# Level tables for batches after the first: assembled in padded DRAM scratch and loaded whole, with a q-major layout of the `ra`, `rc` and `rb` tiles

A Trainium2 kernel in raw Bass, reviewed for correctness before it was run.

## The reference

~~~python
import numpy as np
import jax
import jax.numpy as jnp
def _softmax(x, axis=-1):
    return jax.nn.softmax(x, axis=axis)
def _gelu(x):
    return jax.nn.gelu(x, approximate=True)
def _silu(x):
    return jax.nn.silu(x)
def _sigmoid(x):
    return jax.nn.sigmoid(x)
def _layernorm(x, axis=-1, eps=1e-05):
    m = jnp.mean(x, axis=axis, keepdims=True)
    v = jnp.var(x, axis=axis, keepdims=True)
    return (x - m) / jnp.sqrt(v + eps)
def _scatter_add(tgt, idx, src, axis=0):
    return tgt.at[idx].add(src)
def _segment_sum(src, seg, n):
    return jax.ops.segment_sum(src, seg, n)
kernel_name = 'mk_seq_preln_d1_jaxref_r8_572a75'
def setup_inputs(seed: int=0):
    np.random.seed(seed)
    _w = jnp.asarray
    def _L0_attn_setup():
        import jax, jax.numpy as jnp
        import numpy as np
        D_MODEL = 128
        H = 8
        S = 128
        HD = 128
        LV = 12
        B = 2
        T = 256
        def _level_structure(t, num_levels):
            idx = np.arange(t)
            d = idx[:, None] - idx[None, :]
            lvl = np.where(d <= 0, 0, np.floor(np.log2(np.maximum(d, 1))).astype(np.int64) + 1)
            lvl = np.minimum(lvl, num_levels - 1)
            mask = d >= 0
            return (jnp.asarray(lvl), jnp.asarray(mask))
        key = jax.random.key(seed)
        ks = jax.random.split(key, 8)
        sd = 1.0 / np.sqrt(D_MODEL)
        return {'x': jax.random.normal(ks[0], (B, T, D_MODEL), jnp.float32), 'Wq': jax.random.normal(ks[1], (H * S, D_MODEL), jnp.float32) * sd, 'Wk': jax.random.normal(ks[2], (H * S, D_MODEL), jnp.float32) * sd, 'Wv': jax.random.normal(ks[3], (H * HD, D_MODEL), jnp.float32) * sd, 'Wg': jax.random.normal(ks[4], (H, D_MODEL), jnp.float32) * sd, 'bg': jnp.zeros((H,), jnp.float32), 'Wdl': jax.random.normal(ks[5], (H * LV, D_MODEL), jnp.float32) * sd, 'Lparam': jnp.ones((H, LV), jnp.float32), 'Wo': jax.random.normal(ks[6], (D_MODEL, H * HD), jnp.float32) / np.sqrt(H * HD), 'ln_g': jnp.ones((D_MODEL,), jnp.float32), 'ln_b': jnp.zeros((D_MODEL,), jnp.float32)}
    _L0_attn_in = _L0_attn_setup()
    def _L0_ffn_setup():
        import jax, jax.numpy as jnp
        import numpy as np
        IN_DIM = 128
        OUT_DIM = 128
        NUM_EXPERTS = 8
        TOP_K = 2
        key = jax.random.key(seed)
        ks = jax.random.split(key, 5)
        s = 1.0 / np.sqrt(IN_DIM)
        x = jax.random.normal(ks[0], (4, 256, IN_DIM), dtype=jnp.float32)
        Wg = jax.random.uniform(ks[1], (IN_DIM, NUM_EXPERTS), jnp.float32, -s, s)
        bg = jnp.zeros((NUM_EXPERTS,), jnp.float32)
        We = jax.random.uniform(ks[2], (NUM_EXPERTS, OUT_DIM, IN_DIM), jnp.float32, -s, s)
        be = jax.random.uniform(ks[3], (NUM_EXPERTS, OUT_DIM), jnp.float32, -s, s)
        return {'x': x, 'Wg': Wg, 'bg': bg, 'We': We, 'be': be}
    _L0_ffn_in = _L0_ffn_setup()
    _d = {'L0_attn_x': _L0_attn_in['x'], 'L0_attn_Wq': _L0_attn_in['Wq'], 'L0_attn_Wk': _L0_attn_in['Wk'], 'L0_attn_Wv': _L0_attn_in['Wv'], 'L0_attn_Wg': _L0_attn_in['Wg'], 'L0_attn_bg': _L0_attn_in['bg'], 'L0_attn_Wdl': _L0_attn_in['Wdl'], 'L0_attn_Lparam': _L0_attn_in['Lparam'], 'L0_attn_Wo': _L0_attn_in['Wo'], 'L0_attn_ln_g': _L0_attn_in['ln_g'], 'L0_attn_ln_b': _L0_attn_in['ln_b'], 'L0_ffn_Wg': _L0_ffn_in['Wg'], 'L0_ffn_bg': _L0_ffn_in['bg'], 'L0_ffn_We': _L0_ffn_in['We'], 'L0_ffn_be': _L0_ffn_in['be']}
    _x0 = _d['L0_attn_x']
    _d['L0_attn_x'] = jax.random.normal(jax.random.fold_in(jax.random.key(seed), 1), (8, 1024, 128), dtype=_x0.dtype)
    del _x0
    return _d
def reference(L0_attn_x, L0_attn_Wq, L0_attn_Wk, L0_attn_Wv, L0_attn_Wg, L0_attn_bg, L0_attn_Wdl, L0_attn_Lparam, L0_attn_Wo, L0_attn_ln_g, L0_attn_ln_b, L0_ffn_Wg, L0_ffn_bg, L0_ffn_We, L0_ffn_be):
    def _L0_attn_ref(x, Wq, Wk, Wv, Wg, bg, Wdl, Lparam, Wo, ln_g, ln_b):
        import jax, jax.numpy as jnp
        import numpy as np
        D_MODEL = 128
        H = 8
        S = 128
        HD = 128
        LV = 12
        B = 2
        T = 256
        def _level_structure(t, num_levels):
            idx = np.arange(t)
            d = idx[:, None] - idx[None, :]
            lvl = np.where(d <= 0, 0, np.floor(np.log2(np.maximum(d, 1))).astype(np.int64) + 1)
            lvl = np.minimum(lvl, num_levels - 1)
            mask = d >= 0
            return (jnp.asarray(lvl), jnp.asarray(mask))
        b, t, _ = x.shape
        q = (x @ Wq.T).reshape(b, t, H, S)
        k = (x @ Wk.T).reshape(b, t, H, S)
        v = (x @ Wv.T).reshape(b, t, H, HD)
        g = -jax.nn.softplus(x @ Wg.T + bg)
        dl = (x @ Wdl.T).reshape(b, t, H, LV)
        lam = jax.nn.softplus(dl + Lparam[None, None])
        G = jnp.cumsum(g, axis=1)
        lvl, mask = _level_structure(t, LV)
        scale = 1.0 / np.sqrt(S)
        scores = jnp.einsum('bthd,bshd->bhts', q, k) * scale
        Gh = G.transpose(0, 2, 1)
        logdecay = Gh[:, :, :, None] - Gh[:, :, None, :]
        logdecay = jnp.where(mask[None, None], logdecay, -jnp.inf)
        decay = jnp.exp(logdecay)
        lvl_oh = jax.nn.one_hot(lvl, LV, dtype=x.dtype)
        lamw = jnp.einsum('bthl,tsl->bhts', lam, lvl_oh)
        A = scores * decay * lamw
        y = jnp.einsum('bhts,bshd->bthd', A, v).reshape(b, t, H * HD)
        out = y @ Wo.T + x
        mu = out.mean(-1, keepdims=True)
        var = out.var(-1, keepdims=True)
        return (out - mu) * jax.lax.rsqrt(var + 1e-05) * ln_g + ln_b
    def _L0_ffn_ref(x, Wg, bg, We, be):
        import jax, jax.numpy as jnp
        import numpy as np
        IN_DIM = 128
        OUT_DIM = 128
        NUM_EXPERTS = 8
        TOP_K = 2
        gate = jax.nn.softmax(x @ Wg + bg, axis=-1)
        topk_vals, topk_idx = jax.lax.top_k(gate, TOP_K)
        onehot = jax.nn.one_hot(topk_idx, NUM_EXPERTS, dtype=gate.dtype)
        gate_sparse = jnp.einsum('bsk,bske->bse', topk_vals, onehot)
        gate_sparse = gate_sparse / jnp.sum(gate_sparse, axis=-1, keepdims=True)
        y = jnp.einsum('bsi,eoi->bseo', x, We) + be[None, None, :, :].transpose(0, 1, 2, 3)
        out = jnp.einsum('bseo,bse->bso', y, gate_sparse)
        return out
    x = L0_attn_x
    x = x + _L0_attn_ref(_layernorm(x, axis=-1), L0_attn_Wq, L0_attn_Wk, L0_attn_Wv, L0_attn_Wg, L0_attn_bg, L0_attn_Wdl, L0_attn_Lparam, L0_attn_Wo, L0_attn_ln_g, L0_attn_ln_b)
    x = x + _L0_ffn_ref(_layernorm(x, axis=-1), L0_ffn_Wg, L0_ffn_bg, L0_ffn_We, L0_ffn_be)
    return x
_drawn_inputs = setup_inputs
def setup_inputs(seed=0):
    import zlib
    import numpy as np
    out = dict(_drawn_inputs(seed))
    spreads = {'L0_attn_bg': (0.0, 0.345),
     'L0_attn_Lparam': (1.0, 0.2),
     'L0_attn_ln_g': (1.0, 0.2),
     'L0_attn_ln_b': (0.0, 0.1),
     'L0_ffn_bg': (0.0, 0.1)}
    factors = {'L0_ffn_be': 2.931}
    for name, (base, spread) in spreads.items():
        noise = np.random.default_rng([zlib.crc32(name.encode()), seed]).standard_normal(out[name].shape)
        drawn = base * np.exp(spread * noise) if base else spread * noise
        out[name] = jnp.asarray(drawn.astype(out[name].dtype))
    for name, factor in factors.items():
        out[name] = (out[name] * factor).astype(out[name].dtype)
    return out
~~~

## The kernel before

This version passed the check below.

Parts that the change does not touch are left out, as marked.

~~~python
from contextlib import ExitStack
import numpy as np
import concourse.bass as bass
from concourse import mybir
P = 128
B, T, D = 8, 1024, 128
H = 8
LV = 12
E = 8
NC = T // P
NH = B * H
NLV = 11
LOW = 8
HIGH = NLV - LOW
ND = 5
FAR = ((3, 9), (ND, 10))
FAR0 = FAR[0][0]
NS = NC - ND
NQ = NS * P
NF = (NC - FAR0) * P
TA = P // (2 * LOW)
NTA = P // TA
TB = 16
NTB = P // TB
KB = 2 * HIGH * TB
HF = P // 2
NLOG = LV * H + H
SCALE = 1.0 / np.sqrt(np.float32(P))
EPS = 1e-5
FLOOR = -60000.0
NEVER, PAIR, BEYOND = -60000.0, 8.0, 3000.0
# ... lines 32 to 35 left out
ALU = mybir.AluOpType
ACT = mybir.ActivationFunctionType
AX = mybir.AxisListType.X
W_AT = [sum(min(ND, NC - k) for k in range(j)) for j in range(NC)]
NT = sum(min(ND, NC - j) for j in range(NC))
BIAS_AT = [sum(NC - k for k in range(d)) for d in range(NC)]
GROUPS = []
for _lo in (0, T // 2):
    for _j in range(NC):
        _a = max(_j * P, _lo)
        _b = min(_lo + T // 2, (_j + ND) * P)
        if _a < _b:
            GROUPS.append((_j, _a, _b))
NG = len(GROUPS)
FIRST_OF = [[_a // (T // 2) for _j, _a, _b in GROUPS].index(f) for f in range(2)]
UNITS = [[(0, 0, 8)], [(1, 1, 7)], [(2, 2, 6)], [(4, 4, 4)]]
NU = len(UNITS)
CONST = {}
_at = 0
for _name, _n in (("ma0", NTA * P), ("ma1", NTA * P), ("mb2", NTB * P), ("mb4", NTB * P),
                  ("ident", P), ("tri", P), ("suf", P), ("first", E), ("off", TA)):
    CONST[_name] = (_at, _at + _n)
    _at += _n
NCONST = _at
NMASK = CONST["ident"][0]
NCST = NCONST
def constants():
    def level(d):
        return np.where(d <= 0, 0, np.floor(np.log2(np.maximum(d, 1))).astype(np.int64) + 1)
    out = np.zeros((P, NCONST), np.float32)
    row = np.arange(P)
    s = np.arange(P)[None, None, :]
    def put(name, a):
        lo, hi = CONST[name]
        a = a.reshape(a.shape[0], -1)
        out[:a.shape[0], lo:hi] = a
    l_a, q_a = (row // 2 % LOW)[:, None, None], (row // (2 * LOW))[:, None, None]
    t_a = np.arange(NTA)[None, :, None] * TA + q_a
    end = np.arange(NTA)[None, :, None] * TA + TA - 1
    at_zero, final, low_part = l_a == 0, q_a == TA - 1, (row % 2)[:, None, None]
    ma0 = ((s <= t_a) & (level(t_a - s) == l_a)).astype(np.float32)
    ma0 += np.where(at_zero & (s > end), np.where(final, 1.0, BEYOND * low_part), 0.0)
    put("ma0", ma0)
    col = np.arange(TA)[None, :]
    off = np.where(q_a[:, 0] > col, NEVER, np.where(col == TA - 1, PAIR - 2 * PAIR * low_part[:, 0], 0.0))
    put("off", off * at_zero[:, 0] * (q_a[:, 0] != col))
    put("ma1", level(P + t_a - s) == l_a + 1)
    rb = np.arange(KB)
    l_b, q_b = (rb // 2 % HIGH + LOW)[:, None, None], (rb // (2 * HIGH))[:, None, None]
    t_b = np.arange(NTB)[None, :, None] * TB + q_b
    for d in (2, 4):
        put(f"mb{d}", level(d * P + t_b - s) == l_b)
    put("ident", row[None, :] == row[:, None])
    put("tri", row[:, None] <= row[None, :])
    put("suf", row[:, None] > row[None, :])
    out[:, CONST["first"][0]:CONST["first"][1]] = E - np.arange(E)
    return out
def program(nc, x, Wq, Wk, Wv, Wg, bg, Wdl, Lparam, Wo, ln_g, ln_b, fWg, fbg, fWe, fbe, masks, table, out):
    m_dram = nc.dram_tensor("m_scratch", [H, P, 2, P], F32, kind="Internal").ap()
    n_dram = nc.dram_tensor("n_scratch", [H // 2, P, 2, 2, P], F32, kind="Internal").ap()
    ea_dram = nc.dram_tensor("ea_scratch", [B, H * (LOW + 1), 2, T], F16, kind="Internal").ap()
    eb_dram = nc.dram_tensor("eb_scratch", [B, H * HIGH, 2, T], F16, kind="Internal").ap()
    ef_dram = nc.dram_tensor("ef_scratch", [B, HIGH * H + H, NF], F32, kind="Internal").ap()
    with ExitStack() as outer:
        def sb(name, shape, dt=F32):
            return outer.enter_context(nc.sbuf_tensor(name, shape, dt))
        cst = sb("cst", [P, NCST - NMASK])
        mask = sb("mask", [P, NMASK], F16)
        rows = sb("rows", [P, NLOG + 2 * P + E])
        wet_hi = sb("wet_hi", [P, E * P], F32R)
        wet_lo = sb("wet_lo", [P, E * P], F32R)
        fwg2 = sb("fwg2", [P, 2 * E], F32R)
        wcat = sb("wcat", [P, NLOG])
        def c(name, rows_=P):
            return cst[0:rows_, CONST[name][0] - NMASK:CONST[name][1] - NMASK]
        def m(name, rows_=P):
            return mask[0:rows_, CONST[name][0]:CONST[name][1]]
        main_stage(nc, x, Wq, Wk, Wv, Wg, bg, Wdl, Lparam, Wo, ln_g, ln_b, fWg, fbg, fWe, fbe, masks, table, out,
                   m_dram, n_dram, ea_dram, eb_dram, ef_dram, cst, mask, m, c, rows,
                   wet_hi, wet_lo, fwg2, wcat)
MEAN_VAR = 6
LAG = 6
NA = LAG + 1
Q_U, NV = 2, 4
FULL = [g for g, (_j, _a, _b) in enumerate(GROUPS) if _b - _a == P]
SPLIT = [g for g in range(NG) if g not in FULL]
X_SLOT = sorted(GROUPS[g][0] for g in FULL)
V_KEYS = [GROUPS[g][0] for g in FULL if GROUPS[g][0] >= NS]
V_SLOT = {j: s for s, j in enumerate(list(range(NS)) + V_KEYS)}
V_FULL_INC = [sum(2 if j < NS else 1 for j in (2 * u, 2 * u + 1) if j in V_SLOT) for u in range(NC // 2)]
BIAS_STEPS = ND + 1
BIAS_STEPS_FAR = NS + 1
SLOTS = H * NG
HALF = T // 2
HC = NC // 2
N_LEV = NLV * H
NA_ROWS = (LOW + 1) * H
NB_AT = 96
NB_END = NB_AT + HIGH * H
NE_ROWS = NB_END + H
HALF_B = TB // 2
LAST_XB = (5, 13)
NGATE = 18
CHAIN_TILE = 6
U_AT = {0: 0, 3: 1, 5: 2, 7: 3}
FAR_AT = {10: 0}
B_AT = {15: 0}
S_AT = {32: 0}
C_OUT = {33: 0}
X_AT = {43: 0}
Q_AT = {5: 0, 21: 1}
V_AT = {11: 0, 23: 1, 40: 2, 46: 3}
Q_OUT = {8: 0, 21: 1}
V_HIGH = {8: 0, 26: 1, 38: 2, 44: 3}
V_LOW = {17: 0, 31: 1, 41: 2, 52: 3}
PE_MORE = {9: [('Y', 0)], 37: [('Y', 1)], 76: [('T', 0)], 85: [('Z', 0)], 96: [('T', 1)], 124: [('X', 0)],
# ... lines 152 to 155 left out
DVE_MORE = {5: [('t_stat', 2)], 16: [('t_stat', 1), ('t_stat', 0), ('t_stat', 3), ('stat1', 1)], 27: [('o', 1)],
# ... lines 157 to 165 left out
ACT_MORE = {11: [('y', 0)], 47: [('y', 1)], 50: [('t_apply', 0)], 58: [('t_apply', 1)], 59: [('t_apply', 3)],
# ... lines 167 to 170 left out
POOL_MORE = {5: [('t_dev', 0)], 44: [('xb', 0)], 52: [('dev1', 0), ('apply1', 1)], 57: [('apply1', 0)],
# ... lines 172 to 174 left out
TOKEN_PIECES = ("T", "Z", "G", "EL")
AUX_KINDS = ("q", "v", "S", "Y", "T", "Z", "X", "L", "G", "EL", "H")
LAST_TAKER = {"Y": (ACT_MORE, "y"), "T": (DVE_MORE, "t_low"), "Z": (DVE_MORE, "z"), "G": (DVE_MORE, "sums"),
# ... lines 178 to 196 left out
FIRST_PIECES = [("C", 0, 0), ("R", 0, 0), ("T", 0, 0), ("T", 0, 1), ("Z", 0, 0), ("Z", 0, 1), ("G", 0, 0),
                ("EL", 0, 0), ("EL", 0, 1), ("q", 0, 0), ("q", 0, 1), ("v", 0, 0), ("v", 0, 1), ("v", 0, 2), ("v", 0, 3),
                ("q", 1, 0), ("q", 1, 1)]
LAST_PIECES = [("Y", B - 1, 0), ("Y", B - 1, 1), ("X", B - 1, 0), ("X", B - 1, 1), ("L", B - 1, 0)]
LAST_SIDE = ((3,), (2, 3))
LAST_CHAIN = 5
AUX_AT = {}
_count, _until = [0, 0], [-1000, -999]
_order = [(p, -99 + _i) for _i, p in enumerate(FIRST_PIECES)]
_order += [p for _n in range(NH) for _g in range(4 * NG) for p in slot_pieces(_n, _g)]
_order += [(p, 4 * NH * NG + _i) for _i, p in enumerate(LAST_PIECES)]
for _p, _at in _order:
    _k = 0 if _until[0] < _until[1] else 1
    AUX_AT[_p] = (len(AUX_AT), _k, _count[_k])
    _count[_k] += 1
    _until[_k] = _at
def main_stage(nc, x, Wq, Wk, Wv, Wg, bg, Wdl, Lparam, Wo, ln_g, ln_b, fWg, fbg, fWe, fbe, masks, table, out,
               m_dram, n_dram, ea_dram, eb_dram, ef_dram, cst, mask, m, c, rows,
               wet_hi, wet_lo, fwg2, wcat):
    with ExitStack() as ctx:
        def sb(name, shape, dt=F32):
            return ctx.enter_context(nc.sbuf_tensor(name, shape, dt))
        def pb(name, shape):
            return ctx.enter_context(nc.psum_tensor(name, shape, F32))
        def sem(name):
            return ctx.enter_context(nc.semaphore(name))
        xt_hi = [sb(f"xt_hi{k}", [P, T], F32R) for k in range(2)]
        xt_lo = [sb(f"xt_lo{k}", [P, T], F32R) for k in range(2)]
        mt = [sb(f"mt{k}", [P, 2, P], F32R) for k in range(2)]
        nt = sb("nt", [P, 2, 2, P], F32R)
        ra = [sb(f"ra{k}", [P, NTA, TA, NC], F16) for k in range(2)]
        rc = [sb(f"rc{k}", [P, NTA, TA, NC], F16) for k in range(2)]
        rb = [sb(f"rb{k}", [KB, NTB, TB, NC], F16) for k in range(2)]
        far = [sb(f"far{k}", [P, NF]) for k in range(2)]
        farther = [sb(f"farther{k}", [P, NF - (FAR[1][0] - FAR0) * P]) for k in range(2)]
        q_hi = [sb(f"q_hi{k}", [P, T], F32R) for k in range(2)]
        q_lo = [sb(f"q_lo{k}", [P, T], F32R) for k in range(2)]
        q_full = [sb(f"q_full{k}", [P, len(FULL), P]) for k in range(2)]
        x_full = [sb(f"x_full{k}", [P, len(FULL), P]) for k in range(2)]
# ... lines 236 to 243 left out
        with nc.sbuf_tensor("a_lo_all", [P, NA * 512], F32R) as a_lo_all:
# ... lines 245 to 275 left out
        yt = late[:, 0, :]
        def first_use(at, n, rows_=P):
            return w_all[0:rows_, at:at + n]
        WD = H * P
# ... lines 280 to 300 left out
        NB = len(last_banks)
# ... lines 302 to 306 left out
        s_m, s_wot, s_wotc, s_n, s_wet = (sem(n) for n in ("s_m", "s_wot", "s_wotc", "s_n", "s_wet"))
        s_hi, s_lo, s_mst, s_nst = (sem(n) for n in ("s_hi", "s_lo", "s_mst", "s_nst"))
        s_cat, s_rows, s_fwg, s_wes, s_wetc = (sem(n) for n in ("s_cat", "s_rows", "s_fwg", "s_wes", "s_wetc"))
        ra_in, rb_in, rc_in, m_in, far_in, farther_in = ([sem(f"{n}{k}") for k in range(2)] for n in (
            "ra_in", "rb_in", "rc_in", "m_in", "far_in", "farther_in"))
        w_far_done, qw_sum, qw_done, c_done, cq_done = (sem(n) for n in ("w_far_done", "qw_sum", "qw_done", "c_done", "cq_done"))
        l_mm, w_done, far_done, zeroed = sem("l_mm"), sem("w_done"), sem("far_done"), sem("zeroed")
        s_mm, a_done, a_hi_done, a_lo_done = sem("s_mm"), sem("a_done"), sem("a_hi_done"), sem("a_lo_done")
        q_full_done, x_full_done = sem("q_full_done"), sem("x_full_done")
        q_hi_done, v_hi_done, v_full_done = sem("q_hi_done"), sem("v_hi_done"), sem("v_full_done")
        o_done, y_done, y_base, ready = sem("o_done"), sem("y_done"), sem("y_base"), sem("ready")
        aux_full, aux_free = sem("aux_full"), [sem(f"aux_free{k}") for k in range(2)]
        t = {k: sem(f"t_{k}") for k in ("x_in st mv ve rs sh xn0 xn1 xt hi abs exp ln lam g lamc sums run run_far bias ek lnl ell el_far el_hi "
                                        "el_lo stored").split()}
        e = {k: sem(f"e_{k}") for k in ("x_in xb st1 mv1 ve1 rs1 r0 r1 x1 st2 mv2 ve2 rs2 ms2 sh2 x20 x21 hi gate gexp gates "
                                        "chain total last h_full h_act h_chain side").split()}
        out_done = [sem(f"out_done{f}") for f in range(2)]
        RA_IN, RB_IN, EL = TA * 16, TB * 16, 5 * 16
        lng = rows[:, NLOG:NLOG + P]
        lnb = rows[:, NLOG + P:NLOG + 2 * P]
        fb = rows[:, NLOG + 2 * P:NLOG + 2 * P + E]
        halves = [slice(f * HC, (f + 1) * HC) for f in range(2)]
        def bank(piece):
            return aux[:, AUX_AT[piece][1], :]
        def freed(piece):
            return aux_free[AUX_AT[piece][1]]
        def wait_full(eng, piece):
            eng.wait_ge(aux_full, AUX_AT[piece][0] + 1)
        def wait_taken(eng, piece):
            eng.wait_ge(freed(piece), AUX_AT[piece][2] + 1)
        def part_of(n, g):
            return n * len(SPLIT) + SPLIT.index(g) + 1
        def v_ring(p):
            r0, r1 = (2 * p) % 3, (2 * p + 1) % 3
            return (slice(r0, r0 + 2), False) if r1 > r0 else (slice(0, 3, 2), True)
        def tiles_of(part):
# ... lines 343 to 347 left out
        def over(row, n, tiles):
            return row[:, None, :].broadcast_to([P, tiles, n])
        def over_experts(col):
            return col[:, :, None].broadcast_to([P, NC, E])
        def permuted(src, r0, r1, q, f):
            return src[r0:r1, :].rearrange("r (q t i) -> r q t i", q=q, i=NC)[:, :, :, f * HC:(f + 1) * HC]
        def per_head(t_):
            return t_.rearrange("p (h c) -> p h c", h=H)
        def store_el_part(eng, b, part):
            src = (elt_hi, elt_lo)[part]
            eng.dma_start(ea_dram[b, :, part], src[0:NA_ROWS, :]).then_inc(t["stored"], 16)
            eng.dma_start(eb_dram[b, :, part], src[NB_AT:NB_END, :]).then_inc(t["stored"], 16)
        def load_low(eng, n, qs, tables, first, landed):
            b, h = divmod(n, H)
            at = h * (LOW + 1) + first
            for q in qs:
                eng.dma_start(tables[n % 2][q * 2 * LOW:(q + 1) * 2 * LOW, :, q, :],
                              ea_dram[b, at:at + LOW, :, q * T // TA:(q + 1) * T // TA]
                              .rearrange("l r (t i) -> (l r) t i", i=NC)).then_inc(landed[n % 2], 16)
        def load_ra(eng, n, qs):
            load_low(eng, n, qs, ra, 0, ra_in)
        def load_rc(eng, n, qs):
            load_low(eng, n, qs, rc, 1, rc_in)
        def load_rb(eng, n, qs):
            b, h = divmod(n, H)
            for q in qs:
                eng.dma_start(rb[n % 2][q * 2 * HIGH:(q + 1) * 2 * HIGH, :, q, :],
                              eb_dram[b, h * HIGH:(h + 1) * HIGH, :, q * T // TB:(q + 1) * T // TB]
                              .rearrange("l r (t i) -> (l r) t i", i=NC)).then_inc(rb_in[n % 2], 16)
        def store_el_far(eng, b):
            eng.dma_start(ef_dram[b], el_far).then_inc(t["stored"], 16)
        def load_far(eng, n):
            b, h = divmod(n, H)
            eng.dma_start(far[n % 2][:, :], ef_dram[b, h * HIGH + FAR[0][1] - LOW, :].partition_broadcast(P)).then_inc(
                far_in[n % 2], 16)
        def load_farther(eng, n):
            b, h = divmod(n, H)
            eng.dma_start(farther[n % 2][:, :], ef_dram[b, HIGH * H + h, NF - NQ:].partition_broadcast(P)).then_inc(
                farther_in[n % 2], 16)
        def token_dst(b, i):
            return x_key[b % 2][:, i, :] if i < NS else tx[:, i, :]
        EL_ROWS = ((0, NA_ROWS, TA), (NB_AT, NB_END, TB))
        def l_region(n, u):
# ... lines 391 to 406 left out
        def pool_mean_var(pool, b, stats, mv, ve, s_st, s_mv, s_ve):
# ... lines 408 to 419 left out
            pool.tensor_tensor(ve[:, :], mv[:, 4, :], mv[:, 5, :], ALU.add).then_inc(s_ve, 2)
        def apply(eng, b, i0, dst, src, rs, sh, s_sh, s_dst):
            eng.wait_ge(s_sh, 2 * b + i0 // HC + 1)
            for i in range(i0, i0 + 2):
                eng.tensor_scalar(dst(i), src[:, i, :], rs[:, i:i + 1], sh[:, i:i + 1],
                                  ALU.mult, ALU.add).then_inc(s_dst, 1)
        def token_apply(eng, b, i0):
            apply(eng, b, i0, lambda i: token_dst(b, i), tx, t_rs, t_sh, t["sh"], t[f"xn{i0 // HC}"])
        def second_apply(eng, b, i0):
            apply(eng, b, i0, lambda i: yx[:, i, :], yn, e_rs2, e_sh2, e["sh2"], e[f"x2{i0 // HC}"])
        with nc.Block() as block:
            @block.sync
            def _(sp):
                def load_x(b):
                    if b:
                        sp.wait_ge(t["stored"], EL * b)
                    sp.dma_start(tx[:, :, :], x[b].rearrange("(i t) c -> t i c", i=NC)).then_inc(t["x_in"], 16)
                def store_el(b):
                    for f in range(2):
                        wait_taken(sp, ("EL", b, f))
                    sp.wait_ge(t["el_lo"], 2 * (b + 1))
                    sp.wait_ge(t["el_far"], 2 * (b + 1))
                    for part in range(2):
                        store_el_part(sp, b, part)
                    store_el_far(sp, b)
                def load_levels(n):
                    if n >= 2:
                        sp.wait_ge(l_mm, NU * (n - 1))
                    sp.wait_ge(t["stored"], EL * (n // H + 1))
                    load_ra(sp, n, range(TA))
                    load_rc(sp, n, range(TA))
                    load_rb(sp, n, range(TB))
                    if n >= 2:
                        sp.wait_ge(far_done, n - 1)
                    load_far(sp, n)
                def load_next_farther(n):
                    sp.wait_ge(cq_done, n - 1)
                    sp.wait_ge(t["stored"], EL * (n // H + 1))
                    load_farther(sp, n)
                def load_last_x():
                    sp.wait_ge(t["stored"], EL * B)
                    sp.wait_ge(e["xb"], 2 * (B - 1))
                    sp.dma_start(tx[:, :, :], x[B - 1].rearrange("(i t) c -> t i c", i=NC)).then_inc(e["x_in"], 16)
                def first_m(n):
                    sp.dma_start(mt[n][:, :, :].bitcast(F32), m_two[:, n, :, :]).then_inc(m_in[n], 16)
                def first_n():
                    for i in range(2):
                        sp.dma_start(nt[:, :, i, :].bitcast(F32), n_two[:, i, :, :].bitcast(F32)).then_inc(n_in, 16)
                def load_m(n):
                    wait_full(sp, ("q", n - 2, 1))
                    sp.dma_start(mt[n % 2][:, :, :].bitcast(F32), m_dram[n % H]).then_inc(m_in[n % 2], 16)
                def load_n(p):
                    if p:
                        wait_taken(sp, ("v", p - 1, NV - 1))
                    swap = v_ring(p)[1]
                    for i in range(2):
                        sp.dma_start(nt[:, :, i, :].bitcast(F32),
                                     n_dram[p % (H // 2), :, :, 1 - i if swap else i, :]).then_inc(n_in, 16)
                def load_residual(b):
                    wait_full(sp, ("Y", b, 1))
# ... lines 480 to 484 left out
                def store_weights(n):
                    if n == 0:
                        sp.dma_start(m_dram.rearrange("h c k n -> c h (k n)"),
                                     m_two[:, :, :, :].rearrange("c h k n -> c h (k n)")).then_inc(s_mst, 16)
                    else:
                        for part in range(2):
                            for i in range(2):
                                sp.dma_start(n_dram[:, :, part, i].rearrange("g c n -> c g n"),
                                             n_two[:, i::2, part, :].bitcast(F32)).then_inc(s_nst, 16)
                load_x(0)
                sp.dma_start(cst[:, :], table).then_inc(s_cst, 16)
                sp.dma_start(per_head(wq), Wq.rearrange("(h e) c -> e h c", h=H)).then_inc(s_qk, 16)
                sp.dma_start(per_head(wk), Wk.rearrange("(h e) c -> e h c", h=H)).then_inc(s_qk, 16)
                sp.dma_start(wo, Wo).then_inc(s_vo, 16)
                sp.dma_start(per_head(wv), Wv.rearrange("(h e) c -> e h c", h=H)).then_inc(s_vo, 16)
                sp.dma_start(per_head(we), fWe.rearrange("e o c -> o e c")).then_inc(s_we, 16)
                sp.dma_start(mask[:, :], masks).then_inc(mask_in, 16)
                sp.wait_ge(s_hi, 1)
                sp.wait_ge(s_lo, 1)
                for n in range(2):
                    first_m(n)
                store_weights(0)
                for f in range(2):
                    wait_taken(sp, ("EL", 0, f))
                sp.wait_ge(t["el_lo"], 2)
                store_el_part(sp, 0, 1)
                sp.wait_ge(s_hi, 2)
                sp.wait_ge(s_lo, 2)
                first_n()
                sp.wait_ge(t["stored"], EL)
                sp.wait_ge(zeroed, 6)
                load_ra(sp, 0, range(TA // 2))
                load_rc(sp, 0, range(TA // 2))
                load_rb(sp, 0, range(HALF_B, TB))
                load_farther(sp, 0)
# ... lines 520 to 532 left out
                for n in range(NH):
                    b, h = divmod(n, H)
                    if h == 0:
                        if b >= 2:
# ... lines 537 to 539 left out
                    if h == 5 and b + 2 < B:
                        load_x(b + 2)
                    if h == 5 and b == B - 1:
                        load_last_x()
                    if h == 6 and b:
                        store_out(b - 1, 0)
                    if n + 3 < NH:
                        load_m(n + 3)
                    if h == 4 and b + 1 < B:
                        store_el(b + 1)
                    if n + 2 < NH:
                        load_next_farther(n + 2)
                    if n + 3 < NH:
# ... lines 553 to 563 left out
            def _(pool):
# ... lines 565 to 586 left out
                def first_apply(b, i0):
                    for i in range(i0, i0 + 2):
                        pool.tensor_scalar(yn[:, i, :], yn[:, i, :], e_mv1[:, 0, i:i + 1], e_rs1[:, i:i + 1],
                                           ALU.add, ALU.mult).then_inc(e["r0"], 1)
                def scale_y(b, f):
                    pool.wait_ge(e["r0"], NC * b + (f + 1) * HC)
                    pool.tensor_tensor(yn[:, halves[f], :], yn[:, halves[f], :], over(lng, P, HC), ALU.mult).then_inc(e["r1"], 1)
                def add_x(b, f):
# ... lines 595 to 663 left out
                pool.memset(mhalf[:, :], -0.5).then_inc(ready, 1)
                for k in range(2):
                    pool.memset(rb[k][:, :, :, :], 0.0).then_inc(zeroed, 1)
                    pool.memset(rc[k][:, :, :, :], 0.0).then_inc(zeroed, 1)
                pool.wait_ge(s_cst, 16)
                for k in range(2):
                    pool.tensor_copy(ra[k][:, :, :, :], c("off")[:, None, :, None].broadcast_to([P, NTA, TA, NC])).then_inc(zeroed, 1)
                pool.wait_ge(ready, 3)
                token_deviation(0)
                for i0 in range(HC, NC, 2):
                    token_apply(pool, 0, i0)
                for n in range(NH):
                    b, h = divmod(n, H)
                    for place in range(4 * NG):
                        if place % 4 == 1 and place // 4 in SPLIT:
# ... lines 679 to 689 left out
            def _(act):
# ... lines 691 to 754 left out
                    act.activation(x_full[b % 2][:, slot:slot + len(keys), :],
                                   bank(("T", b, f)).rearrange("p (i c) -> p i c", c=P)[:, keys[0]:keys[-1] + 1:step, :],
                                   ACT.Copy).then_inc(x_full_done, 1)
                    act.activation(xt_hi[b % 2][:, f * HALF:(f + 1) * HALF], bank(("T", b, f)), ACT.Copy).then_inc(t["hi"], 1)
                def token_abs(b):
                    if b:
                        act.wait_ge(t["stored"], EL * b)
                    for f in range(2):
                        wait_taken(act, ("Z", b, f))
                    act.activation(lz[:, :, :], z[:, :, :], ACT.Abs).then_inc(t["abs"], 1)
                def token_exp(b):
                    act.wait_ge(t["abs"], b + 1)
                    act.activation(lz[:, :, :], lz[:, :, :], ACT.Exp, scale=-1.0).then_inc(t["exp"], 1)
# ... lines 768 to 773 left out
                def level_high(b, f):
                    piece = ("EL", b, f)
                    wait_full(act, piece)
                    at = (f * HC - FAR0) * P
# ... lines 778 to 841 left out
                for at, n, src in ((0, LV * H, Lparam.rearrange("(a h) l -> a (h l)", a=1)),
# ... lines 843 to 845 left out
                                   (NLOG + 2 * P, E, fbg.rearrange("(a h) -> a h", a=1))):
                    act.dma_start(row1[0:1, at:at + n], src).then_inc(s_row, 16)
                act.dma_start(fwg, fWg).then_inc(s_row, 16)
                for f in range(2):
# ... lines 850 to 865 left out
                key_factors(0)
                act.wait_ge(t["stored"], EL)
                act.wait_ge(zeroed, 6)
                load_ra(act, 0, range(TA // 2, TA))
                load_rc(act, 0, range(TA // 2, TA))
# ... lines 871 to 909 left out
            def _(dve):
# ... lines 911 to 956 left out
                def first_v(u):
# ... lines 958 to 962 left out
                    for j, src in ((2 * u, bank(piece)[:, 0:2 * P]), (2 * u + 1, bank(piece)[:, 2 * P:4 * P])):
                        if j in V_KEYS:
                            dve.tensor_copy(v_full[:, r, V_SLOT[j], :], src.rearrange("p (e n) -> p e n", e=2)).then_inc(v_full_done, 1)
                        elif j in V_SLOT:
                            for e_ in range(2):
# ... lines 968 to 984 left out
                def take_o(b, f):
# ... lines 986 to 988 left out
                    dve.tensor_tensor(yt[:, cols], o_ps[:, cols], yt[:, cols], ALU.add).then_inc(y_done, 1)
                def statistics(src, stats, i0, s_st):
                    for i in range(i0, i0 + 2):
                        dve.bn_stats(stats[:, i, :], src[:, i, :]).then_inc(s_st, 1)
                def token_statistics(b, i0):
                    dve.wait_ge(t["x_in"], 16 * (b + 1))
# ... lines 995 to 1005 left out
                def add_biases(b, f):
                    piece = ("Z", b, f)
                    wait_full(dve, piece)
                    dve.tensor_tensor(z[:, halves[f], :], bank(piece)[:, 0:HC * NLOG].rearrange("p (i n) -> p i n", i=HC),
                                      over(rows[:, 0:NLOG], NLOG, HC), ALU.add).then_inc(freed(piece), 1)
                def softplus(b, f):
                    dve.wait_ge(t["ln"], b + 1)
                    dve.scalar_tensor_tensor(z[:, halves[f], :], z[:, halves[f], :], 0.0, lz[:, halves[f], :], ALU.max,
                                             ALU.add).then_inc(t["lam"], 1)
                def guard(b):
                    dve.wait_ge(t["lam"], 2 * (b + 1))
                    dve.tensor_scalar(gd[:, :, :], z[:, :, LV * H:NLOG], -1.0, None, ALU.mult).then_inc(t["g"], 1)
                    dve.tensor_scalar(z[:, :, 0:N_LEV], z[:, :, 0:N_LEV], 1e-19, None, ALU.max).then_inc(t["lamc"], 1)
                by_head = sums[:, :, :, :].rearrange("p k i h -> p k h i")
                def take_sums(b):
# ... lines 1021 to 1025 left out
                    wait_taken(dve, piece)
                    dve.tensor_scalar(bias[k][:, :, 0:NC], by_head[:, 0], -1.0, -FLOOR, ALU.mult, ALU.min).then_inc(t["bias"], 1)
                    dve.tensor_scalar(run[:, :, :], sums[:, 0], FLOOR, None, ALU.max).then_inc(t["run"], 1)
                    dve.tensor_tensor(run_far[:, 0, :], sums[:, 2, NS, :], sums[:, 2, NS + 1, :], ALU.add).then_inc(t["run_far"], 1)
                    for i in range(1, NS):
# ... lines 1031 to 1062 left out
                def low_logs(b, f):
                    piece = ("EL", b, f)
                    for part, (r0, r1, q) in enumerate(EL_ROWS):
                        dve.wait_ge(t["el_hi"], b * 4 + f * 2 + part + 1)
                        dve.tensor_tensor(permuted(elt_lo, r0, r1, q, f),
                                          bank(piece)[r0:r1, :].rearrange("r (i t q) -> r q t i", q=q, i=HC),
                                          permuted(elt_hi, r0, r1, q, f),
                                          ALU.subtract).then_inc(freed(piece) if part else t["el_lo"], 1)
                def first_statistics(b, i0):
                    wait_taken(dve, ("Y", b, i0 // HC))
# ... lines 1073 to 1075 left out
                def last_products(f):
                    for i in range(f * HC, (f + 1) * HC):
                        dve.scalar_tensor_tensor(yn[:, i, :], yn[:, i, :], e_mv1[:, 0, i:i + 1], lng, ALU.add,
                                                 ALU.mult).then_inc(e["r0"], 1)
                def last_sums(f):
                    b = B - 1
                    dve.wait_ge(e["rs1"], upto(b, f))
                    dve.wait_ge(e["xb"], 2 * b + f + 1)
                    for i in range(f * HC, (f + 1) * HC):
                        dve.wait_ge(e["r0"], NC * b + i + 1)
                        last = dve.scalar_tensor_tensor(yn[:, i, :], yn[:, i, :], e_rs1[:, i:i + 1], tx[:, i, :], ALU.mult,
                                                        ALU.add)
# ... lines 1088 to 1159 left out
                def add_up(b, hh):
# ... lines 1161 to 1167 left out
                    for acc, k, need in turns:
# ... lines 1169 to 1175 left out
                        else:
                            ins = dve.scalar_tensor_tensor(acc[:, i, :], bank(piece)[:, k * P:(k + 1) * P],
                                                           gl[0][:, i, ex:ex + 1], acc[:, i, :], ALU.mult, ALU.add)
                        ins.then_inc(freed(piece) if last else e["chain"], 1)
                def more(b, place):
                    for kind, i in DVE_MORE.get(place, ()):
# ... lines 1182 to 1225 left out
                dve.tensor_copy(rows[:, 0:LV * H].rearrange("p (l h) -> p l h", h=H),
                                pr[:, 0:LV * H].rearrange("p (h l) -> p l h", h=H)).then_inc(s_rows, 1)
                dve.tensor_copy(rows[:, LV * H:], pr[:, LV * H:NLOG + 2 * P + E]).then_inc(freed(("R", 0, 0)), 1)
                for i0 in range(0, HC, 2):
                    token_apply(dve, 0, i0)
# ... lines 1231 to 1315 left out
            def _(pe):
                def three(o, a_hi, a_lo, hi, lo):
                    pe.matmul(o, a_hi, hi, start=True, stop=False)
                    pe.matmul(o, a_hi, lo, start=False, stop=False)
                    return pe.matmul(o, a_lo, hi, start=False, stop=True)
                def unit(n, u):
                    k = n % 2
                    if u == 0:
                        pe.wait_ge(ra_in[k], RA_IN * (n // 2 + 1))
                    if u == 1:
                        pe.wait_ge(rc_in[k], RA_IN * (n // 2 + 1))
                    if u == 2:
                        pe.wait_ge(rb_in[k], RB_IN * (n // 2 + 1))
                    if n:
                        pe.wait_ge(w_done, n * NU + u)
                    elif u >= 2:
                        pe.wait_ge(w_done, u - 1)
                    elif u:
                        pe.wait_ge(s_hi, 2)
# ... lines 1335 to 1337 left out
                    def mm(f, o, lhsT, rhs):
                        r = pe.matmul(o, lhsT, rhs, start=not started[f], stop=True, skip_group_check=True)
                        started[f] = True
                        return r
                    for d, i0, cnt in UNITS[u]:
                        l_bank = [l_region(n, u)[:, f, slot * HF:(slot + cnt) * HF].rearrange("p (c i) -> p c i", i=cnt)
                                  for f in range(2)]
                        if d <= 1:
                            for tb in range(NTA):
                                f, at = divmod(tb * TA, HF)
                                last = mm(f, l_bank[f][:, at:at + TA, :], m(f"ma{d}")[:, tb * P:(tb + 1) * P],
                                          (ra, rc)[d][k][:, tb, :, i0:i0 + cnt])
                        if d in (2, 4):
                            for tb in range(NTB):
                                f, at = divmod(tb * TB, HF)
                                last = mm(f, l_bank[f][:, at:at + TB, :], m(f"mb{d}", KB)[:, tb * P:(tb + 1) * P],
                                          rb[k][:, tb, :, i0:i0 + cnt])
                        slot += cnt
                    last.then_inc(l_mm, 1)
                def scores(n, g):
                    j, t0, t1 = GROUPS[g]
                    k, b = n % 2, n // H
                    if n == 0 and g == 0:
# ... lines 1361 to 1366 left out
                    if g in FULL:
                        pe.matmul(s_ps[:, g % 2, 0:P], x_full[b % 2][:, X_SLOT.index(j), :],
                                  q_full[k][:, FULL.index(g), :], start=True, stop=True).then_inc(s_mm, 1)
                        return
                    three(s_ps[:, g % 2, 0:t1 - t0], xt_hi[b % 2][:, keys], xt_lo[b % 2][:, keys],
                          q_hi[k][:, t0:t1], q_lo[k][:, t0:t1]).then_inc(s_mm, 1)
# ... lines 1373 to 1590 left out
                for u in range(Q_U):
                    query(0, u)
                pe.wait_ge(mask_in, 16)
                keep_busy(s_ps[:, 1, :], 7)
                for u in range(2):
# ... lines 1596 to 1632 left out
_INS = ["L0_attn_x", "L0_attn_Wq", "L0_attn_Wk", "L0_attn_Wv", "L0_attn_Wg", "L0_attn_bg", "L0_attn_Wdl",
        "L0_attn_Lparam", "L0_attn_Wo", "L0_attn_ln_g", "L0_attn_ln_b", "L0_ffn_Wg", "L0_ffn_bg", "L0_ffn_We",
        "L0_ffn_be"]
def kernel(**inputs):
# ... lines 1637 to 1640 left out
    for name in _INS:
        arr = np.ascontiguousarray(inputs[name])
        arrays[f"in_{name}"] = arr
        args.append(nc.dram_tensor(f"in_{name}", arr.shape, mybir.dt.from_np(arr.dtype), kind="ExternalInput").ap())
    table = constants()
    arrays["in_masks"] = np.ascontiguousarray(table[:, :NMASK].astype(np.float16))
    args.append(nc.dram_tensor("in_masks", [P, NMASK], F16, kind="ExternalInput").ap())
    arrays["in_table"] = np.ascontiguousarray(table[:, NMASK:])
    args.append(nc.dram_tensor("in_table", [P, NCONST - NMASK], F32, kind="ExternalInput").ap())
    args.append(nc.dram_tensor("out_0", [B, T, D], F32, kind="ExternalOutput").ap())
# ... lines 1651 to 1654 left out
~~~

## The change

The level tables `ra`, `rc` and `rb` are block diagonal and were filled for every head by 32 small DMAs, one per diagonal block. For batches 1 to 7 the change builds each head's complete table in DRAM instead. The constant padding is written once per slot, the diagonal blocks are stored straight from `elt_hi` and `elt_lo` through a skewed view, and each table then arrives in one contiguous DMA. The SBUF tiles are reordered to `[P, TA, NTA, NC]` so that a DRAM row matches a partition row, and batch 0 keeps the old route because its tables are needed early.

~~~diff
--- before.py
+++ after.py
@@ -51,14 +51,17 @@
 UNITS = [[(0, 0, 8)], [(1, 1, 7)], [(2, 2, 6)], [(4, 4, 4)]]
 NU = len(UNITS)
 CONST = {}
 _at = 0
-for _name, _n in (("ma0", NTA * P), ("ma1", NTA * P), ("mb2", NTB * P), ("mb4", NTB * P),
+for _name, _n in (("ma0", NTA * P), ("ma1", NTA * P), ("mb2", NTB * P), ("mb4", NTB * P), ("pad_a", T), ("pad_0", T),
                   ("ident", P), ("tri", P), ("suf", P), ("first", E), ("off", TA)):
     CONST[_name] = (_at, _at + _n)
     _at += _n
 NCONST = _at
 NMASK = CONST["ident"][0]
+NHELD = CONST["pad_a"][0]
+LEN_A = TA * (2 * LOW * T + T // TA)
+LEN_B = TB * (2 * HIGH * T + T // TB)
 NCST = NCONST
 def constants():
     def level(d):
         return np.where(d <= 0, 0, np.floor(np.log2(np.maximum(d, 1))).astype(np.int64) + 1)
@@ -78,8 +81,10 @@
     put("ma0", ma0)
     col = np.arange(TA)[None, :]
     off = np.where(q_a[:, 0] > col, NEVER, np.where(col == TA - 1, PAIR - 2 * PAIR * low_part[:, 0], 0.0))
     put("off", off * at_zero[:, 0] * (q_a[:, 0] != col))
+    pad = off * at_zero[:, 0] * (q_a[:, 0] != col)
+    put("pad_a", np.broadcast_to(pad[:, :, None, None], (P, TA, NTA, NC)))
     put("ma1", level(P + t_a - s) == l_a + 1)
     rb = np.arange(KB)
     l_b, q_b = (rb // 2 % HIGH + LOW)[:, None, None], (rb // (2 * HIGH))[:, None, None]
     t_b = np.arange(NTB)[None, :, None] * TB + q_b
@@ -94,14 +99,16 @@
     m_dram = nc.dram_tensor("m_scratch", [H, P, 2, P], F32, kind="Internal").ap()
     n_dram = nc.dram_tensor("n_scratch", [H // 2, P, 2, 2, P], F32, kind="Internal").ap()
     ea_dram = nc.dram_tensor("ea_scratch", [B, H * (LOW + 1), 2, T], F16, kind="Internal").ap()
     eb_dram = nc.dram_tensor("eb_scratch", [B, H * HIGH, 2, T], F16, kind="Internal").ap()
+    pa_dram, pc_dram = (nc.dram_tensor(n, [2, H, LEN_A], F16, kind="Internal").ap() for n in ("pa_scratch", "pc_scratch"))
+    pb_dram = nc.dram_tensor("pb_scratch", [2, H, LEN_B], F16, kind="Internal").ap()
     ef_dram = nc.dram_tensor("ef_scratch", [B, HIGH * H + H, NF], F32, kind="Internal").ap()
     with ExitStack() as outer:
         def sb(name, shape, dt=F32):
             return outer.enter_context(nc.sbuf_tensor(name, shape, dt))
         cst = sb("cst", [P, NCST - NMASK])
-        mask = sb("mask", [P, NMASK], F16)
+        mask = sb("mask", [P, NHELD], F16)
         rows = sb("rows", [P, NLOG + 2 * P + E])
         wet_hi = sb("wet_hi", [P, E * P], F32R)
         wet_lo = sb("wet_lo", [P, E * P], F32R)
         fwg2 = sb("fwg2", [P, 2 * E], F32R)
@@ -110,9 +117,9 @@
             return cst[0:rows_, CONST[name][0] - NMASK:CONST[name][1] - NMASK]
         def m(name, rows_=P):
             return mask[0:rows_, CONST[name][0]:CONST[name][1]]
         main_stage(nc, x, Wq, Wk, Wv, Wg, bg, Wdl, Lparam, Wo, ln_g, ln_b, fWg, fbg, fWe, fbe, masks, table, out,
-                   m_dram, n_dram, ea_dram, eb_dram, ef_dram, cst, mask, m, c, rows,
+                   m_dram, n_dram, ea_dram, eb_dram, pa_dram, pc_dram, pb_dram, ef_dram, cst, mask, m, c, rows,
                    wet_hi, wet_lo, fwg2, wcat)
 MEAN_VAR = 6
 LAG = 6
 NA = LAG + 1
@@ -210,9 +217,9 @@
     AUX_AT[_p] = (len(AUX_AT), _k, _count[_k])
     _count[_k] += 1
     _until[_k] = _at
 def main_stage(nc, x, Wq, Wk, Wv, Wg, bg, Wdl, Lparam, Wo, ln_g, ln_b, fWg, fbg, fWe, fbe, masks, table, out,
-               m_dram, n_dram, ea_dram, eb_dram, ef_dram, cst, mask, m, c, rows,
+               m_dram, n_dram, ea_dram, eb_dram, pa_dram, pc_dram, pb_dram, ef_dram, cst, mask, m, c, rows,
                wet_hi, wet_lo, fwg2, wcat):
     with ExitStack() as ctx:
         def sb(name, shape, dt=F32):
             return ctx.enter_context(nc.sbuf_tensor(name, shape, dt))
@@ -223,11 +230,11 @@
         xt_hi = [sb(f"xt_hi{k}", [P, T], F32R) for k in range(2)]
         xt_lo = [sb(f"xt_lo{k}", [P, T], F32R) for k in range(2)]
         mt = [sb(f"mt{k}", [P, 2, P], F32R) for k in range(2)]
         nt = sb("nt", [P, 2, 2, P], F32R)
-        ra = [sb(f"ra{k}", [P, NTA, TA, NC], F16) for k in range(2)]
-        rc = [sb(f"rc{k}", [P, NTA, TA, NC], F16) for k in range(2)]
-        rb = [sb(f"rb{k}", [KB, NTB, TB, NC], F16) for k in range(2)]
+        ra = [sb(f"ra{k}", [P, TA, NTA, NC], F16) for k in range(2)]
+        rc = [sb(f"rc{k}", [P, TA, NTA, NC], F16) for k in range(2)]
+        rb = [sb(f"rb{k}", [KB, TB, NTB, NC], F16) for k in range(2)]
         far = [sb(f"far{k}", [P, NF]) for k in range(2)]
         farther = [sb(f"farther{k}", [P, NF - (FAR[1][0] - FAR0) * P]) for k in range(2)]
         q_hi = [sb(f"q_hi{k}", [P, T], F32R) for k in range(2)]
         q_lo = [sb(f"q_lo{k}", [P, T], F32R) for k in range(2)]
@@ -320,9 +327,11 @@
                                         "el_lo stored").split()}
         e = {k: sem(f"e_{k}") for k in ("x_in xb st1 mv1 ve1 rs1 r0 r1 x1 st2 mv2 ve2 rs2 ms2 sh2 x20 x21 hi gate gexp gates "
                                         "chain total last h_full h_act h_chain side").split()}
         out_done = [sem(f"out_done{f}") for f in range(2)]
-        RA_IN, RB_IN, EL = TA * 16, TB * 16, 5 * 16
+        EL, EL_MORE = 5 * 16, (6 * H + 1) * 16
+        PADS = 3 * H * 16
+        padded = sem("padded")
         lng = rows[:, NLOG:NLOG + P]
         lnb = rows[:, NLOG + P:NLOG + 2 * P]
         fb = rows[:, NLOG + 2 * P:NLOG + 2 * P + E]
         halves = [slice(f * HC, (f + 1) * HC) for f in range(2)]
@@ -360,19 +369,40 @@
         def load_low(eng, n, qs, tables, first, landed):
             b, h = divmod(n, H)
             at = h * (LOW + 1) + first
             for q in qs:
-                eng.dma_start(tables[n % 2][q * 2 * LOW:(q + 1) * 2 * LOW, :, q, :],
+                eng.dma_start(tables[n % 2][q * 2 * LOW:(q + 1) * 2 * LOW, q, :, :],
                               ea_dram[b, at:at + LOW, :, q * T // TA:(q + 1) * T // TA]
                               .rearrange("l r (t i) -> (l r) t i", i=NC)).then_inc(landed[n % 2], 16)
+        def stored_upto(b):
+            return EL + EL_MORE * (b - 1) if b else 0
+        def tables_in(n, first):
+            k = n // 2 + 1
+            return 16 * (first * min(k, H // 2) + max(k - H // 2, 0))
+        def pad_tables(eng, b, h):
+            for dram, rows_, name in ((pa_dram, P, "pad_a"), (pc_dram, P, "pad_0"), (pb_dram, KB, "pad_0")):
+                eng.dma_start(dram[b % 2, h, 0:rows_ * T].rearrange("(r x) -> r x", x=T),
+                              masks[0:rows_, CONST[name][0]:CONST[name][1]]).then_inc(padded, 16)
+        def store_tables(eng, b, h):
+            for part, src in enumerate((elt_hi, elt_lo)):
+                for dram, r0, n_l, q in ((pa_dram, h * (LOW + 1), LOW, TA), (pc_dram, h * (LOW + 1) + 1, LOW, TA),
+                                         (pb_dram, NB_AT + h * HIGH, HIGH, TB)):
+                    to = dram[b % 2, h].rearrange("(q x) -> q x", q=q)[:, 0:2 * n_l * T].rearrange(
+                        "q (l r y) -> l r q y", l=n_l, r=2)[:, part, :, 0:T // q]
+                    eng.dma_start(to, src[r0:r0 + n_l, :].rearrange("l (q y) -> l q y", q=q)).then_inc(t["stored"], 16)
+        def load_tables(eng, n):
+            b, h = divmod(n, H)
+            for dram, rows_, to, landed in ((pa_dram, P, ra, ra_in), (pc_dram, P, rc, rc_in), (pb_dram, KB, rb, rb_in)):
+                eng.dma_start(to[n % 2][:, :, :, :].rearrange("p q t i -> p (q t i)"),
+                              dram[b % 2, h, 0:rows_ * T].rearrange("(r x) -> r x", x=T)).then_inc(landed[n % 2], 16)
         def load_ra(eng, n, qs):
             load_low(eng, n, qs, ra, 0, ra_in)
         def load_rc(eng, n, qs):
             load_low(eng, n, qs, rc, 1, rc_in)
         def load_rb(eng, n, qs):
             b, h = divmod(n, H)
             for q in qs:
-                eng.dma_start(rb[n % 2][q * 2 * HIGH:(q + 1) * 2 * HIGH, :, q, :],
+                eng.dma_start(rb[n % 2][q * 2 * HIGH:(q + 1) * 2 * HIGH, q, :, :],
                               eb_dram[b, h * HIGH:(h + 1) * HIGH, :, q * T // TB:(q + 1) * T // TB]
                               .rearrange("l r (t i) -> (l r) t i", i=NC)).then_inc(rb_in[n % 2], 16)
         def store_el_far(eng, b):
             eng.dma_start(ef_dram[b], el_far).then_inc(t["stored"], 16)
@@ -431,34 +461,38 @@
             @block.sync
             def _(sp):
                 def load_x(b):
                     if b:
-                        sp.wait_ge(t["stored"], EL * b)
+                        sp.wait_ge(t["stored"], stored_upto(b))
                     sp.dma_start(tx[:, :, :], x[b].rearrange("(i t) c -> t i c", i=NC)).then_inc(t["x_in"], 16)
                 def store_el(b):
                     for f in range(2):
                         wait_taken(sp, ("EL", b, f))
                     sp.wait_ge(t["el_lo"], 2 * (b + 1))
                     sp.wait_ge(t["el_far"], 2 * (b + 1))
-                    for part in range(2):
-                        store_el_part(sp, b, part)
+                    sp.wait_ge(padded, PADS * min(b, 2))
                     store_el_far(sp, b)
+                    for h in range(H):
+                        store_tables(sp, b, h)
                 def load_levels(n):
                     if n >= 2:
                         sp.wait_ge(l_mm, NU * (n - 1))
-                    sp.wait_ge(t["stored"], EL * (n // H + 1))
-                    load_ra(sp, n, range(TA))
-                    load_rc(sp, n, range(TA))
-                    load_rb(sp, n, range(TB))
+                    sp.wait_ge(t["stored"], stored_upto(n // H + 1))
+                    if n < H:
+                        load_ra(sp, n, range(TA))
+                        load_rc(sp, n, range(TA))
+                        load_rb(sp, n, range(TB))
+                    else:
+                        load_tables(sp, n)
                     if n >= 2:
                         sp.wait_ge(far_done, n - 1)
                     load_far(sp, n)
                 def load_next_farther(n):
                     sp.wait_ge(cq_done, n - 1)
-                    sp.wait_ge(t["stored"], EL * (n // H + 1))
+                    sp.wait_ge(t["stored"], stored_upto(n // H + 1))
                     load_farther(sp, n)
                 def load_last_x():
-                    sp.wait_ge(t["stored"], EL * B)
+                    sp.wait_ge(t["stored"], stored_upto(B))
                     sp.wait_ge(e["xb"], 2 * (B - 1))
                     sp.dma_start(tx[:, :, :], x[B - 1].rearrange("(i t) c -> t i c", i=NC)).then_inc(e["x_in"], 16)
                 def first_m(n):
                     sp.dma_start(mt[n][:, :, :].bitcast(F32), m_two[:, n, :, :]).then_inc(m_in[n], 16)
@@ -497,9 +531,9 @@
                 sp.dma_start(per_head(wk), Wk.rearrange("(h e) c -> e h c", h=H)).then_inc(s_qk, 16)
                 sp.dma_start(wo, Wo).then_inc(s_vo, 16)
                 sp.dma_start(per_head(wv), Wv.rearrange("(h e) c -> e h c", h=H)).then_inc(s_vo, 16)
                 sp.dma_start(per_head(we), fWe.rearrange("e o c -> o e c")).then_inc(s_we, 16)
-                sp.dma_start(mask[:, :], masks).then_inc(mask_in, 16)
+                sp.dma_start(mask[:, :], masks[:, 0:NHELD]).then_inc(mask_in, 16)
                 sp.wait_ge(s_hi, 1)
                 sp.wait_ge(s_lo, 1)
                 for n in range(2):
                     first_m(n)
@@ -542,8 +576,11 @@
                     if h == 5 and b == B - 1:
                         load_last_x()
                     if h == 6 and b:
                         store_out(b - 1, 0)
+                    if b < 2 and h < H // 2:
+                        for k in range(2):
+                            pad_tables(sp, b + 1, 2 * h + k)
                     if n + 3 < NH:
                         load_m(n + 3)
                     if h == 4 and b + 1 < B:
                         store_el(b + 1)
@@ -666,9 +703,9 @@
                     pool.memset(rb[k][:, :, :, :], 0.0).then_inc(zeroed, 1)
                     pool.memset(rc[k][:, :, :, :], 0.0).then_inc(zeroed, 1)
                 pool.wait_ge(s_cst, 16)
                 for k in range(2):
-                    pool.tensor_copy(ra[k][:, :, :, :], c("off")[:, None, :, None].broadcast_to([P, NTA, TA, NC])).then_inc(zeroed, 1)
+                    pool.tensor_copy(ra[k][:, :, :, :], c("off")[:, :, None, None].broadcast_to([P, TA, NTA, NC])).then_inc(zeroed, 1)
                 pool.wait_ge(ready, 3)
                 token_deviation(0)
                 for i0 in range(HC, NC, 2):
                     token_apply(pool, 0, i0)
@@ -757,9 +794,9 @@
                                    ACT.Copy).then_inc(x_full_done, 1)
                     act.activation(xt_hi[b % 2][:, f * HALF:(f + 1) * HALF], bank(("T", b, f)), ACT.Copy).then_inc(t["hi"], 1)
                 def token_abs(b):
                     if b:
-                        act.wait_ge(t["stored"], EL * b)
+                        act.wait_ge(t["stored"], stored_upto(b))
                     for f in range(2):
                         wait_taken(act, ("Z", b, f))
                     act.activation(lz[:, :, :], z[:, :, :], ACT.Abs).then_inc(t["abs"], 1)
                 def token_exp(b):
@@ -1320,13 +1357,13 @@
                     return pe.matmul(o, a_lo, hi, start=False, stop=True)
                 def unit(n, u):
                     k = n % 2
                     if u == 0:
-                        pe.wait_ge(ra_in[k], RA_IN * (n // 2 + 1))
+                        pe.wait_ge(ra_in[k], tables_in(n, TA))
                     if u == 1:
-                        pe.wait_ge(rc_in[k], RA_IN * (n // 2 + 1))
+                        pe.wait_ge(rc_in[k], tables_in(n, TA))
                     if u == 2:
-                        pe.wait_ge(rb_in[k], RB_IN * (n // 2 + 1))
+                        pe.wait_ge(rb_in[k], tables_in(n, TB))
                     if n:
                         pe.wait_ge(w_done, n * NU + u)
                     elif u >= 2:
                         pe.wait_ge(w_done, u - 1)
@@ -1345,14 +1382,14 @@
                         if d <= 1:
                             for tb in range(NTA):
                                 f, at = divmod(tb * TA, HF)
                                 last = mm(f, l_bank[f][:, at:at + TA, :], m(f"ma{d}")[:, tb * P:(tb + 1) * P],
-                                          (ra, rc)[d][k][:, tb, :, i0:i0 + cnt])
+                                          (ra, rc)[d][k][:, :, tb, i0:i0 + cnt])
                         if d in (2, 4):
                             for tb in range(NTB):
                                 f, at = divmod(tb * TB, HF)
                                 last = mm(f, l_bank[f][:, at:at + TB, :], m(f"mb{d}", KB)[:, tb * P:(tb + 1) * P],
-                                          rb[k][:, tb, :, i0:i0 + cnt])
+                                          rb[k][:, :, tb, i0:i0 + cnt])
                         slot += cnt
                     last.then_inc(l_mm, 1)
                 def scores(n, g):
                     j, t0, t1 = GROUPS[g]
~~~

## The check

The check is the build for the chip, then a run in the instruction-level simulator with its race detector on. The run must end, and the outputs must be finite and agree with the reference within bounds. The ways it can end:

A. it passes
B. a data race: two accesses to the same memory (SBUF, PSUM or DRAM) that nothing orders, a PSUM bank conflict among them
C. a semaphore race: a wait that different increments can meet, or an increment or clear that is not ordered with a wait and can change what the wait sees
D. deadlock or hang: instructions wait on each other for ever, whether the build finds the cycle, the simulator stops, or the run times out
E. NaN or inf turns up in an output or on the way
F. wrong values: finite, but they differ from the reference by more than the check allows
G. a read of memory that was never written or still holds another tile's data, or an access out of bounds
H. the build refuses the kernel: no space, an operand or instruction that the hardware rules do not allow, or a check of the builder such as low-precision accumulation
I. the chip stops the program with an error

## The review, before the run

**Skewed DRAM view.** Table row `q*16 + l*2 + part` has 1024 columns, and its diagonal block starts at column `q*128`. The address is therefore q·16512 + l·2048 + part·1024 + y.
- `LEN_A` = 8·(16384+128) = 132096, which splits into 8 rows of 16512. The slice `0:2*n_l*T` splits into l=8, r=2, y=1024, and `0:T // q` keeps 128.
- The last element written is 7·16512 + 7·2048 + 1024 + 127 = 131071, inside the 128·1024 elements that are loaded.
- For `pb`, 16·(6144+64) = 99328, row stride 6208, with the same agreement over 96 rows.
- The tail past `rows_*T` is never read.
- Sources `h*(LOW+1)`, `h*(LOW+1)+1` and `NB_AT + h*HIGH` select the rows the old `ea_dram`/`eb_dram` loads selected. `permuted` already lays columns out as (q, t, i).

**Padding.** `pad_a` is the old `off` pattern broadcast over (t, i). Its values are 0, ±8 and -60000, all exact in fp16. `pad_0` stays zero, as the memsets were. `pad_tables` covers heads 0 to 7 (`2 * h + k`, h<4) of slot 1 during b=0 and of slot 0 during b=1. Every loaded byte is therefore written first.

**Pad, then store (WAW in DRAM).** One batch issues 8·3·16 = 384 = `PADS` increments. `store_el(1)` runs at n=4 and waits for 384. The pads for slot 0 are issued on the same queue only from n=8, so they cannot satisfy that wait. `store_el(2)` at n=12 waits for 768.

**Store, then load (RAW).** `store_tables` makes 6 DMAs per head, and `store_el_far` makes one. The total is 49·16 = 784 = `EL_MORE`. `stored_upto(2)` = 864, the full total. Batch 0 still makes 5 DMAs, 80.

**Slot reuse (WAR).** `store_el(b)` at n=8(b-1)+4 rewrites the slot read by batch b-2, whose last head is 8(b-1)-1. By then SP has passed `sp.wait_ge(l_mm, NU * (n - 1))` for later heads. PE reached those counts only after waiting on `ra_in`, `rc_in` and `rb_in` for the older loads, so the order is transitive.

**`elt_hi`/`elt_lo` reuse.** `token_abs` waits for `stored_upto(b)`, so all 49 stores have landed before ACT refills them. DVE's `low_logs` follows `el_hi`. `load_x` and `load_last_x` carry the new totals too.

**SBUF tables.** A whole-tile load now overwrites off-diagonal bytes as well. The previous reader is head n-2, covered by the `l_mm` wait. The pool fills are covered by `zeroed` 6.

**`tables_in`.** For n=6, k=4 gives 16·8·4 = 512. For n=8, k=5 gives 16·33 = 528. For `rb` at n=8 it gives 16·65. The next load of that parity cannot start before the current head's units finish, so no foreign increment meets the wait.

**Matmul operands.** `[:, :, tb, i0:i0 + cnt]` is [K, q, cnt], matching outputs `at:at + TA` and `at:at + TB`. Only the stride changes.

**Capacity and build.** `mask` keeps 6144 columns (`NHELD`). `cst` width is unchanged. One semaphore is added. The largest `stored` value is 80 + 7·784 = 5568, below the 8192 that `rb_in` reached before. The new DMAs need no cast, fp16 assumed for the `elt` tiles as their old plain stores imply. They touch no PSUM and keep SBUF partitions in dim 0, as the Trainium skill's DMA page requires.

**Deadlock.** The only new wait is `padded`, whose DMAs are issued earlier on SP without dependencies. The longer store burst only delays SP.

**Least trusted place.** The count on `t["stored"]` is no longer linear in the batch. A remaining `EL * b` in code not shown would be too weak a wait. Every visible user was converted or waits for batch 0 alone.

Chances: A 0.87, B 0.05, C 0.01, D 0.02, E 0.005, F 0.02, G 0.01, H 0.01, I 0.005.

Forecast: A.

## The result

The version passed the check. It also gave the right result on a Trainium2 chip.

## Which parts matter

Each of these was run through the same check:

- the change without its part at lines 457 to 670 (from `sp.wait_ge(t["stored"], EL * (n // H + 1))`) of the kernel before: was refused by the build ("AssertionError: in_.size() = 1048576, out.size() = 786432 in_.shape = (128, 8192), out.shape = (128, 6144) /   line 1685, in kernel: program(nc, *args) /   line 120, in program: main_stage(nc, x, Wq, Wk, Wv, Wg, bg, Wdl, Lparam, Wo, ln_g, ln_b, fWg, fbg, fWe, fbe, masks, table, out,")

## Why

**What the runs settle.** The whole change passed the build, the simulator with its race detector, and a run on a chip. The one partial run left out lines 457 to 670 and was refused by the build with "in_.size() = 1048576, out.size() = 786432". Those sizes are 128·8192 and 128·6144. The mask input had grown by `pad_a` and `pad_0`, while the tile was `mask = sb("mask", [P, NHELD], F16)`. The line `sp.dma_start(mask[:, :], masks[:, 0:NHELD])` is therefore required. The refusal came before any simulation, so it says nothing about the semaphores. The rest follows from the code, and the slips below were not run.

**The skewed view.** `LEN_A` is 8·(16·1024 + 128), so splitting it by `q` gives a step of 16512 elements. That is 16 rows down and 128 columns right, exactly one diagonal block. With a length of P·T the step would be 16384, and every block would land in columns 0 to 127. The last element written is 131071, the last one loaded. `LEN_B` does the same with 6144 + 64.

**Padding before blocks.** Both DMAs write the same DRAM bytes. The Trainium skill's DMA page says that sharing a queue does not order two DMAs. `sp.wait_ge(padded, PADS * min(b, 2))` does: one slot needs 8·3·16 = 384 increments. The pads for slot 1 are issued at n=0 to 3, before `store_el(1)` at n=4. Those for slot 0 are issued at n=8 to 11, before `store_el(2)` at n=12. Without an order between the two, a pad could land on a block already stored.

**Blocks before loads.** Each later batch makes 6·8 table stores and one far store, 49·16 = 784 = `EL_MORE`, after 80 for batch 0. `stored_upto` is always the full total. `token_abs(b)` waits for `stored_upto(b)`, so stores of batch b cannot begin while earlier ones are in flight, and a later batch's increments cannot meet an earlier wait. Forgetting the far store would let a wait pass with one store still flying.

**Reuse of a DRAM slot.** `store_el(b)` at n = 8(b−1)+4 overwrites the slot of batch b−2, whose last head is 8(b−1)−1. The loads are ordered through `sp.wait_ge(l_mm, NU * (n - 1))`: PE counts a head's units only after waiting for that head's tables. The calls to `load_levels` in the trip loop lie in omitted lines, so their exact trips are not visible; the race detector's silence supports this part.

**Reuse of an SBUF tile.** The load now overwrites the whole tile, not only the diagonal. The previous reader is head n−2, and `l_mm` at `NU * (n - 1)` covers heads 0 to n−2. Off-diagonal bytes keep their meaning because `pad_a` repeats the `off` pattern that the Pool engine writes for batch 0, and `pad_0` repeats the zeros.

**The count at the change of route.** `tables_in(8, TA)` is 16·(8·4 + 1) = 528. The old formula would give 128·5 = 640. In code order PE waits in `unit(8, 0)`; the next load of that parity is `load_levels(10)`, whose `l_mm` wait of 36 needs `unit(8, 3)`, later in PE's program. PE would wait for SP and SP for PE, a deadlock.

**Layout.** `ra[k][:, :, tb, i0:i0 + cnt]` is still [K, TA, cnt], matching `at:at + TA`. Writers and readers of all three tiles changed together.

**Not settled.** No partial run isolates the `padded` wait, the `stored` totals or `tables_in`. Speed is not shown.

## On a chip

A simulator pass alone leaves open in what order DMAs really land on the engines; the Trainium skill's DMA page says only a full completion count guarantees that data has landed, and the code waits for full totals on `padded` and `stored`. Here a chip run also gave the right result, but nothing shown tells how many times it ran or how fast.

## The review in hindsight

The forecast of A was right. The deciding steps were the counts: 384 for `PADS`, 784 for `EL_MORE`, 528 at n=8 for `tables_in`, and the address sum ending at 131071. Together they closed the order of pads, blocks and loads in DRAM and the change from many DMAs to one. The slot-reuse step rested on `l_mm` and on calls of `load_levels` in lines left out, which the review did not say.

There is also a gap in what was checked. Under capacity the review says that `mask` "keeps 6144 columns (`NHELD`)" but never checks that its load was cut to match. The line `sp.dma_start(mask[:, :], masks[:, 0:NHELD])` settles it, and the partial run shows the build refusing the kernel when that line keeps the full width.

A smaller one: "The only new wait is `padded`" passes over the fact that the changed counts in `tables_in` and `stored_upto` could also deadlock. Both had been worked out elsewhere in the review, so the conclusion stands.

## What to carry to other kernels

When an input gains columns that the chip does not keep, check the tile's width and the slice of its load together; the build refused this kernel when only one of them changed. When a route changes from many DMAs to one part-way through a loop, recompute every wait that counts them, including the first trip after the switch. Where constant padding and live data go to the same DRAM bytes by separate DMAs, look for a wait on the padding's full completion count, because sharing a queue does not order their writes.
